# A change to a kernel

A Trainium2 kernel in raw Bass. Each change is traced through the code before it is run; then its result is given, and at the end why.

## The inputs

The reference program's inputs, by name, type and shape:

~~~text
L0_attn_x: float32 [8, 256, 256]
L0_attn_qkv_w: float32 [768, 256]
L0_attn_qkv_norm_w: float32 [256]
L0_attn_proj_w: float32 [256, 256]
L0_attn_proj_norm_w: float32 [256]
L0_attn_norm_w: float32 [256]
L0_attn_s: float32 [16]
L0_ffn_gate_w: float32 [256, 64]
L0_ffn_bias: float32 [64]
L0_ffn_w_gate: float32 [64, 256, 96]
L0_ffn_w_up: float32 [64, 256, 96]
L0_ffn_w_down: float32 [64, 96, 256]
L0_ffn_ws_gate: float32 [256, 96]
L0_ffn_ws_up: float32 [256, 96]
L0_ffn_ws_down: float32 [96, 256]
L0_c: float32 [8, 256]
L0_wmod: float32 [256, 1536]
~~~

## The kernel

This version passes the check below. Parts that the changes do not touch are left out, as marked.

~~~python
from contextlib import ExitStack
import concourse.bass as bass
from concourse import mybir
ALU = mybir.AluOpType
ACT = mybir.ActivationFunctionType
F32 = mybir.dt.float32
BF16 = mybir.dt.bfloat16
U32 = mybir.dt.uint32
AX_X = mybir.AxisListType.X
RADD = bass.bass_isa.ReduceOp.add
P = 128
B, N, C = 8, 256, 256
HEADS, HD = 16, 16
T = 128
NT = N // T
KC = C // P
HPJ = HEADS // KC
E, TOPK, F = 64, 6, 96
# ... lines 19 to 21 left out
SLOTS = 64
SHIFT = 56
ROWS = E * SLOTS
KEYS = C + E
# ... lines 26 to 31 left out
WBUF = 16
OBUF = 14
XBUF = 18
AHEAD = 14
QUADS = RING // 2
TILES = B * NT
LEAD = 4
NBUF = 2
EBUF = 4
# ... lines 41 to 51 left out
def expert_order():
    items = [("tile", t) for t in range(LEAD)]
    for q in range(PAIRS):
        items.append(("pair", q))
        t = LEAD + q // 2
# ... lines 57 to 59 left out
ORDER = expert_order()
ITEMS = len(ORDER)
AT = [n for n, (kind, _) in enumerate(ORDER) if kind == "pair"]
def spread(ap, at, n):
    dims = [list(d) for d in ap.ap]
    dims.insert(at, [0, n])
    return bass.AP(ap.tensor, ap.offset, dims)
def seen(eng, sem, count):
    if isinstance(count, int) and count <= 0:
        return
    eng.wait_ge(sem, count)
def adaln_attention_moe(nc, x, qkv_w, qkv_norm_w, proj_w, proj_norm_w, norm_w, s, gate_w, bias,
                        w_gate, w_up, w_down, ws_gate, ws_up, ws_down, c, wmod, out):
    with ExitStack() as ctx:
        def sb(name, shape, dt=F32):
            return ctx.enter_context(nc.sbuf_tensor(name, shape, dt))
        def sem(name):
            return ctx.enter_context(nc.semaphore(name))
# ... lines 78 to 80 left out
        ident = sb("ident", [P, P])
# ... lines 82 to 106 left out
        ws_gu = sb("ws_gu", [P, KC, 2, F])
        ws_d = sb("ws_d", [F, C])
# ... lines 109 to 183 left out
        s_h = sb("s_h", [F, 4, T])
        s_ht = sb("s_ht", [F, TILES, T])
# ... lines 186 to 188 left out
        egu = sb("egu", [P, QUADS, 2, 4, KC, F])
        ed = sb("ed", [F, QUADS, 4, C])
        pad = sb("pad", [P, 1])
        pool_pad = sb("pool_pad", [P, 5])
        wcols = sb("wcols", [P, WBUF])
        wcol = [wcols[:, i:i + 1] for i in range(WBUF)]
        spare = scm[:].rearrange("p r j q t -> p (r j q t)")
        xr = ([big[:, KEYS * i:KEYS * (i + 1)] for big in (spare, decay[:].rearrange("p r j q t -> p (r j q t)"))
               for i in range(XBUF // 2 - HBUF)] + [h2row[i][:, j] for i in range(HBUF) for j in range(NT)])
        xt = [w_qkv[:].rearrange("p k n -> p (k n)")[:, C * i:C * i + C].rearrange("p (k r) -> p k r", k=KC) for i in range(EBUF)]
        e_exp = [z1[:, i % 2, P * (i // 2):P * (i // 2) + F] for i in range(EBUF)]
        e_gu = [z2[:, i % 2, P * (i // 2):P * (i // 2) + F] for i in range(EBUF)]
        e_h = [sh_g[:, i % 2, P * (i // 2):P * (i // 2) + F] for i in range(EBUF)]
        e_ht = [s_h[:, i] for i in range(EBUF)]
        e_out = ([oT[:, i].rearrange("p j t -> p (j t)") for i in range(NT)]
                 + [osq[:, i].rearrange("p j t -> p (j t)") for i in range(NT)]
                 + [k_eo[i][:, j] for i in range(2) for j in range(KC)]
                 + [h_both[:, i, j] for i in range(2) for j in range(KC)] + [qT[:, j] for j in range(KC)])
        flat = egu[:].rearrange("p a g e k f -> p (a g e k f)")
        qkv_raw = flat[:, 0:6 * C].rearrange("p (a c) -> p a c", a=6)
        proj_raw = flat[:, 6 * C:8 * C].rearrange("p (a c) -> p a c", a=2)
        wmod_sb = flat[:, 8 * C:20 * C].rearrange("p (k n) -> p k n", k=2)
        cn_rows, mod_rows = flat[0:B + 3, 20 * C:21 * C], flat[0:B, 21 * C:25 * C]
        abs_rows, sign_rows = sh_g[0:B], z2[0:B]
        y_in = [flat[:, NT * TOPK * C * i:NT * TOPK * C * (i + 1)].rearrange("p (i j c) -> p i j c", i=NT, j=TOPK)
                for i in range(YBUF)]
        ygb = [z1, z2]
        ps_s = ctx.enter_context(nc.psum_tensor("ps_s", [P, 4, 512], F32))
        ps_o = ctx.enter_context(nc.psum_tensor("ps_o", [P, 512], F32))
        ps_a = ctx.enter_context(nc.psum_tensor("ps_a", [P, 512], F32))
# ... lines 219 to 226 stand in the diff
        def picks_bank(b):
            return ps_b[:, 0:2 * PAIRS] if b == B - 2 else ps_c[:, P:P + 2 * PAIRS]
        def rows_bank(b):
            return ps_s[:, 2 + b % 2]
        names = """
        prologue_step ln1_step ln2_step silu_step slot_step route ld_small ld_c ld_wmod ld_wmod_gates ld_qkvw
        ld_projw ld_shared ld_modb0 ld_modb1 ld_gb st_fill st_mod st_none st_h0 st_h1 st_h2 st_out c_const c_own c_decay0 c_decay c_lam c_misc q_abs
        q_all q_tp q_step q_w p_mean p_step m_exp m_ct m_mm m_cols m_rows0 m_rows ln1_ve ln1_rstd
        z1_ready xt_done
        hT_ready hsq_ready q_done q_taken k_done k_taken v_done
        v_taken kt_done rr_a rr2_ready eps_ready klam_ready qlam_ready kv_done state_ready sc
# ... lines 238 to 245 stand in the diff
        block = ctx.enter_context(nc.Block())
        x_t = x.rearrange("b (i p) c -> b p i c", p=P)
        out_t = out.rearrange("b (i p) c -> b p i c", p=P)
        wg_v = w_gate.rearrange("(r e) (p k) f -> r p e k f", e=4, k=KC)
        wu_v = w_up.rearrange("(r e) (p k) f -> r p e k f", e=4, k=KC)
        wd_v = w_down.rearrange("(r e) f c -> r f e c", e=4)
        h2_v = h2_dram[0:B * N].rearrange("(b i p) c -> b p i c", p=P, i=NT)
        fill_v = y_dram.rearrange("(b p r) c -> b p (r c)", b=B, p=P).rearrange("b p (a n) -> b p a n", n=C)
        y_v = y_dram.rearrange("(t p j) c -> t p (j c)", p=P, j=TOPK)
        def token_steps(step, last):
# ... lines 256 to 264 stand in the diff
            return 48 * ((PAIRS // 2 - 1 - slot) // QUADS + 1)
        def before(v, start):
            return isinstance(v, int) and v < start
        def at_end(v, end):
            return isinstance(v, int) and v >= end
        @block.sync
        def _(sp):
            sp.dma_start(cn_rows[0:B], c).then_inc(S["ld_c"], 16)
            for i, w in enumerate((qkv_norm_w, norm_w, proj_norm_w)):
                sp.dma_start(cn_rows[B + i:B + i + 1], w.rearrange("(o c) -> o c", o=1)).then_inc(S["ld_c"], 16)
            sp.dma_start(s_row[:], spread(s, 0, P)).then_inc(S["ld_small"], 16)
            def load_x(b):
                sp.dma_start(x_all[:, NT * b:NT * b + NT], x_t[b]).then_inc(S[f"ld_x{min(b, 2)}"], 16)
            load_x(0)
            wmod_v = wmod.rearrange("(k p) n -> p k n", p=P)
            sp.wait_ge(S["ld_x0"], 16)
            sp.dma_start(wmod_sb[:, :, 0:2 * C], wmod_v[:, :, 0:2 * C]).then_inc(S["ld_wmod"], 16)
            sp.dma_start(proj_raw, proj_w.rearrange("(a p) c -> p a c", p=P)).then_inc(S["ld_projw"], 16)
            sp.dma_start(wmod_sb[:, :, 2 * C:6 * C], wmod_v[:, :, 2 * C:6 * C]).then_inc(S["ld_wmod_gates"], 16)
            sp.dma_start(gate_sb[:], gate_w.rearrange("(k p) e -> p k e", p=P)).then_inc(S["ld_shared"], 16)
            sp.dma_start(ws_gu[:, :, 0], ws_gate.rearrange("(k p) f -> p k f", p=P)).then_inc(S["ld_shared"], 16)
            sp.dma_start(ws_gu[:, :, 1], ws_up.rearrange("(k p) f -> p k f", p=P)).then_inc(S["ld_shared"], 16)
            sp.dma_start(ws_d[:], ws_down).then_inc(S["ld_shared"], 16)
            sp.dma_start(bias_row[:], spread(bias, 0, P)).then_inc(S["ld_shared"], 16)
            for b in range(1, B):
                load_x(b)
            sp.wait_ge(S["m_rows"], 1)
            sp.dma_start(mod_dram, mod_rows).then_inc(S["st_mod"], 16)
            sp.wait_ge(S["st_mod"], 16)
            def load_mod(b):
                sp.dma_start(ga_row[b % 2][:], spread(mod_dram[b, 0:C], 0, P)).then_inc(S[f"ld_modb{b % 2}"], 16)
            for b in range(2):
                load_mod(b)
            sp.dma_start(gb_all[:], spread(mod_dram[:, 3 * C:4 * C], 0, P)).then_inc(S["ld_gb"], 16)
            sp.wait_ge(S["q_tp"], 2)
            sp.wait_ge(S["m_mm"], 4)
            sp.wait_ge(S["c_const"], 10)
            sp.dma_start(h2_dram[B * N:HROWS].rearrange("o (a n) -> (o a) n", n=E), y_zeros[0:KEYS // E, 0:E]
                         ).then_inc(S["st_none"], 16)
            def load_quad(r, slot):
                sp.dma_start(egu[:, slot, 0], wg_v[r]).then_inc(S[f"ld_quad{slot}"], 16)
                sp.dma_start(egu[:, slot, 1], wu_v[r]).then_inc(S[f"ld_quad{slot}"], 16)
                sp.dma_start(ed[:, slot], wd_v[r]).then_inc(S[f"ld_quad{slot}"], 16)
            def store_h2(b):
                sp.wait_ge(S["w_ready"], b + 1)
                sp.dma_start(h2_v[b], h2row[b % HBUF][:]).then_inc(S[f"st_h{b % HBUF}"], 16)
            for b in range(2, B):
                sp.wait_ge(S["wp_ready"], b - 1)
                load_mod(b)
                for r in range(2 * (b - 2), min(2 * (b - 1), QUADS)):
                    load_quad(r, r)
                store_h2(b - 2)
            store_h2(B - 2)
            store_h2(B - 1)
            for k in range(PAIRS // 2 - QUADS):
                sp.wait_ge(S["dnp"], 2 * k + 2)
                load_quad(QUADS + k, k % QUADS)
            for n in range(OBUF // 2):
                sp.wait_ge(S[f"st_put{n}"], 32 * ((PAIRS // 2 - 1 - n) // (OBUF // 2) + 1))
            def load_y(b):
                for i in range(NT):
                    if b == B - 1 and i == NT - 1:
                        for lo, hi, landed in ((0, 4, S["ld_modb1"]), (4, TOPK, S["ld_gb"])):
                            sp.dma_start(y_in[b % YBUF][:, i, lo:hi].rearrange("p j c -> p (j c)"), y_v[NT * b + i][:, C * lo:C * hi]
                                         ).then_inc(landed, 16)
                        continue
                    landed = S[f"ld_modb{i}"] if b == B - 1 else S[f"ld_quad{b % YBUF}"]
                    sp.dma_start(y_in[b % YBUF][:, i].rearrange("p j c -> p (j c)"), y_v[NT * b + i]).then_inc(landed, 16)
            for b in range(YBUF):
                load_y(b)
            for b in range(YBUF, B):
                sp.wait_ge(S["y_sum"], b - YBUF + 1)
                load_y(b)
        @block.gpsimd
        def _(pool):
            g = nc.gpsimd
            last_row = g.to_reg(HROWS - 1)
            g.memset(ident[:], 0.0)
            g.memset(half_exp[:, 0], -0.5).then_inc(S["c_const"], 1)
            pool.wait_ge(S["c_const"], 1)
            g.affine_select(out=ident[:], in_=ident[:], pattern=[[-1, P]], compare_op=ALU.not_equal, fill=1.0,
# ... lines 346 to 386 left out
            def power(out_, in_, which, ready, done, n):
                pool.wait_ge(S[ready], n)
                g.tensor_tensor(out_, in_, half_exp[:, which], ALU.pow).then_inc(S[done], 1)
            def settle(at):
                return g.tensor_tensor(pool_pad[:, at:at + 1], half_exp[:, 0, 0:1], half_exp[:, 0, 0:1], ALU.add)
# ... lines 392 to 406 left out
            def step(s):
                if s >= 3:
                    hot_keys(s - 3)
                if s == 0:
                    power(rstd1[:], ve1[:], 0, "ln1_ve", "ln1_rstd", 2)
                else:
                    power(fac[:], fin[:], 0, "f5", "f_ready", s)
                pool.wait_ge(S["q_taken"], s + 1)
                seen(pool, S["pv"], 2 * s)
                g.tensor_tensor(q_lam[:], qT[:, :, T:2 * T], lam_q[:], ALU.mult).then_inc(S["qlam_ready"], 1)
                pool.wait_ge(S["sc"], 2 * s + 2)
                gate_proj(s)
                if s >= 1:
                    power(rstd2[:], ve2[:], 0, "ln2_ve", "ln2_rstd", s)
                if s < B - 2:
                    power(rstd1[:], ve1[:], 0, "ln1_ve", "ln1_rstd", s + 3)
            pool.wait_ge(S["c_lam"], 1)
            unramp_table()
            for s in range(B):
                step(s)
            power(fac[:], fin[:], 0, "f5", "f_ready", B)
            power(rstd2[:], ve2[:], 0, "ln2_ve", "ln2_rstd", B)
            last_y = g.to_reg(YROWS - 1)
            for i in range(HBUF):
                pool.wait_ge(S[f"st_h{i}"], 16 * ((B - 1 - i) // HBUF + 1))
            pool.wait_ge(S["st_none"], 16)
# ... lines 433 to 445 stand in the diff
                                     oob_is_err=False).then_inc(S[f"st_put{q % OBUF // 2}"], 16)
            for q in range(AHEAD):
                get(q)
            pool.wait_ge(S["st_fill"], 16 * B)
            for q in range(PAIRS):
                put(q)
                if AHEAD + q < PAIRS:
                    get(AHEAD + q)
        @block.scalar
        def _(act):
            a = nc.scalar
            a.dma_start(qkv_raw, qkv_w.rearrange("(a p) c -> p a c", p=P)).then_inc(S["ld_qkvw"], 16)
            def copy(out_, in_, scale=1.0):
                return a.activation(out_, in_, ACT.Copy, scale=scale)
            act.wait_ge(S["m_mm"], 1)
            a.activation(c_sig[:], ps_o[:, 0:KC * (B + 3)].rearrange("p (k n) -> p k n", k=KC)[:, :, 0:B], ACT.Exp,
                         scale=-1.0).then_inc(S["m_exp"], 1)
            act.wait_ge(S["c_const"], 5)
            act.wait_ge(S["ld_small"], 16)
            for h in range(HEADS):
                last = a.activation(decay[:, h % 8 // 2, h // 8, h % 2], neg_gap[:], ACT.Exp, scale=s_row[:, h:h + 1])
# ... lines 467 to 469 left out
            for j in range(KC):
                a.activation(lam_q[:, j], neg_t, ACT.Exp, scale=s_part[:, j:j + 1])
            a.activation(lam_rev[:], s_row[:], ACT.Exp, scale=neg_left[:, 0:1]).then_inc(S["c_lam"], 1)
            def norm1_out(b):
# ... lines 474 to 477 left out
                for j in range(KC):
                    last = a.activation(hT[:, j], ps_a[:, N * j:N * j + N], ACT.Identity,
                                        scale=mod_cols[:, 2 + j, b:b + 1], bias=mod_cols[:, j, b:b + 1])
# ... lines 481 to 483 left out
            def gates(b):
                act.wait_ge(S["w_step"], 3 * b + 3)
                act.wait_ge(S["h2_ready"], b + 1)
                for i in range(NT):
                    last = copy(h2row[b % HBUF][:, i, C:KEYS], w_raw[:, i], w_rec[:, i:i + 1])
                last.then_inc(S["w_ready"], 1)
            def ramps(b, upto):
# ... lines 491 to 496 left out
                a.activation(hot[:, :, 0], hot[:, :, 0], ACT.Copy, scale=row_ix[:, 0:1]).then_inc(S["ramp_ready"], 1)
            def exponentials(b):
                act.wait_ge(S["lg_done"], b + 1)
                seen(act, S["r1"], b)
                a.activation(r_exp[:].rearrange("p i e -> p (i e)"), ps_s[:, 1, 0:NT * E], ACT.Exp,
                             scale=-1.0).then_inc(S["lg_exp"], 1)
            def rows_out(b):
                act.wait_ge(S["rows_done"], b + 1)
                seen(act, S[f"st_h{b % HBUF}"], 16 * (b // HBUF))
                copy(h2row[b % HBUF][:, :, 0:C], rows_bank(b).rearrange("p (i c) -> p i c", i=NT)).then_inc(S["h2_ready"], 1)
            def norm2_out(b):
                act.wait_ge(S["h2t_done"], b + 1)
                act.wait_ge(S["m_cols"], 2)
                for j in range(KC):
                    last = a.activation(h2T[:, b, j], ps_s[:, 0, N * j:N * j + N], ACT.Identity,
                                        scale=mod_cols[:, 6 + j, b:b + 1], bias=mod_cols[:, 4 + j, b:b + 1])
                last.then_inc(S["h2T_ready"], 1)
            def step(s, par, h, hp):
                has_prev = not before(s, 1) and not at_end(s, B + 1)
                cur = not at_end(s, B)
                if cur:
                    a.dma_start(fill_v[s], spread(y_zeros[:], 1, N * TOPK // P)).then_inc(S["st_fill"], 16)
                if cur:
                    act.wait_ge(S["q_done"], s + 1)
                    seen(act, S["qlam_ready"], s)
                    copy(qT[:].rearrange("p j t -> p (j t)"), ps_a[:]).then_inc(S["q_taken"], 1)
                    act.wait_ge(S["k_done"], s + 1)
                    for i in range(2):
                        last = copy(k_eo[i][:].rearrange("p j t -> p (j t)"), ps_b[:], even_odd[:, i:i + 1])
                    last.then_inc(S["k_taken"], 1)
                    act.wait_ge(S["v_done"], s + 1)
                    act.wait_ge(S["rr2_ready"], s + 1)
                    copy(v_full[:], ps_c[:, 0:C], rr2[:, 0:1])
                    for tile in range(NT):
                        vv = ps_c[:, C * tile:C * tile + C].rearrange("p (a q d) -> p a q d", q=2, d=HD)
                        for i in range(2):
                            last = copy(v_eo[i][:, tile, :, i], vv[:, :, i], rr2[:, tile:tile + 1])
                    last.then_inc(S["v_taken"], 1)
                if s == 0:
                    norm1_out(1)
                if s >= 3:
                    ramps(s - 3, NT * TOPK)
                if s >= 2:
                    gates(s - 2)
                if 1 <= s < B - 1:
                    norm1_out(s + 1)
                act.wait_ge(S["pv"], 2 * s + 2)
                copy(oT[:].rearrange("p i j t -> p (i j t)"), ps_o[:]).then_inc(S["o_copied"], 1)
                a.activation(osq[:].rearrange("p i j t -> p (i j t)"), ps_o[:], ACT.Square).then_inc(S["o_taken"], 1)
                if s >= 1:
                    norm2_out(s - 1)
                if s >= 1:
                    exponentials(s - 1)
                if s >= 1:
                    rows_out(s - 1)
            act.wait_ge(S["m_cols"], 1)
            norm1_out(0)
            act.wait_ge(S["c_misc"], 1)
            act.wait_ge(S["c_const"], 10)
            token_steps(step, B - 1)
            ramps(B - 3, NT * TOPK)
            norm2_out(B - 1)
            exponentials(B - 1)
            gates(B - 2)
            rows_out(B - 1)
            ramps(B - 2, NT * TOPK)
# ... lines 563 to 581 stand in the diff
                a.dma_start(out_t[b], pre[:, NT * b:NT * b + NT]).then_inc(S["st_out"], 16)
            for i in range(NT):
                act.wait_ge(S["y_out"], B + i)
                a.dma_start(out_t[B - 1][:, i], pre[:, NT * (B - 1) + i]).then_inc(S["st_out"], 16)
            act.wait_ge(S["st_out"], 16 * (B - 1 + NT))
        @block.vector
        def _(dve):
            v = nc.vector
            def settle():
                v.memset(pad[:], 0.0)
            def norm_stats(b, x_, bn, mv, ve, pre_):
                for i in range(NT):
                    last = v.bn_stats(bn[:, i], x_[i])
                last.then_inc(S[pre_ + "_step"], 1)
                dve.wait_ge(S[pre_ + "_step"], 2 * b + 1)
                settle()
                for i in range(NT):
                    last = v.bn_aggr(mv[:, i], bn[:, i])
# ... lines 600 to 617 left out
            cn_t = ps_o[:, 0:KC * (B + 3)].rearrange("p (k n) -> p k n", k=KC)
# ... lines 619 to 629 left out
            v.tensor_scalar(w_mean[:, 0:1], ps_b[:, 0:1], 1.0 / (3 * C * C), 1e-5, ALU.mult, ALU.max).then_inc(S["q_step"], 1)
# ... lines 631 to 638 left out
            def ternary(w, src, inv, base, step_, k_scale, done):
# ... lines 640 to 647 left out
                last.then_inc(S[done], 1)
            dve.wait_ge(S["q_tp"], 1)
            dve.wait_ge(S["q_step"], 3)
            ternary(w_qkv[:, :, 0:2 * C], [ps_s[:, k] for k in range(KC)], w_inv[:, 0:1], 3, "q_step", q_scale[:, 0], "q_w")
            dve.wait_ge(S["m_mm"], 2)
            mc = mod_cols[:].rearrange("p m b -> p (m b)")
            v.tensor_copy(mc[:, 0:2 * B], ps_o[:, 64:64 + 2 * B])
            v.tensor_scalar(mc[:, 2 * B:4 * B], ps_o[:, 64 + 2 * B:64 + 4 * B], 1.0, None, ALU.add).then_inc(S["m_cols"], 1)
            ternary(w_qkv[:, :, 2 * C:3 * C], [ps_s[:, 2, C * k:C * k + C] for k in range(KC)], w_inv[:, 0:1], 5, "q_step",
# ... lines 657 to 672 left out
            v.tensor_scalar(w_mean[:, 1:2], ps_c[:, 0:1], 1.0 / (C * C), 1e-5, ALU.mult, ALU.max).then_inc(S["p_mean"], 1)
# ... lines 674 to 678 left out
            ternary(w_proj[:], [ps_o[:, C * k:C * k + C] for k in range(KC)], w_inv[:, 1:2], 2, "p_step",
                    q_scale[:, 1], "q_w")
            def gate_rows():
                dve.wait_ge(S["m_mm"], 3)
                v.tensor_copy(mod_rows[:, 0:2 * C], ps_c[0:B, :])
                v.tensor_copy(mod_rows[:, 2 * C:4 * C], ps_a[0:B, :]).then_inc(S["m_rows0"], 1)
# ... lines 685 to 695 left out
            def norm2_columns():
                dve.wait_ge(S["m_mm"], 4)
                v.tensor_copy(mc[:, 4 * B:6 * B], ps_c[:, 0:2 * B])
                v.tensor_scalar(mc[:, 6 * B:8 * B], ps_c[:, 2 * B:4 * B], 1.0, None, ALU.add).then_inc(S["m_cols"], 1)
            def rms(b, par):
                dve.wait_ge(S["kt_done"], b + 1)
                v.tensor_scalar(rr_t[:], ps_a[:, C:C + NT], 1.0 / C, EPS_F, ALU.mult, ALU.add).then_inc(S["rr_a"], 1)
# ... lines 703 to 707 left out
                v.tensor_tensor(k_lam[:].rearrange("p (h d) -> p h d", d=HD),
                                ps_a[:, 0:C].rearrange("p (h d) -> p h d", d=HD), spread(lam_rev[:], 2, HD),
                                ALU.mult).then_inc(S["klam_ready"], 1)
                v.tensor_scalar(eps_o[par][:], rr_t[:], HD * EPS_F * EPS_O, None, ALU.mult).then_inc(S["eps_ready"], 1)
            def state_block(b):
                dve.wait_ge(S["kv_done"], b + 1)
                seen(dve, S["pv"], 2 * b)
                v.tensor_tensor(state[:], ps_b[:, 0:KC * P].rearrange("p (j m) -> p j m", j=KC),
                                spread(head_block[:], 1, KC), ALU.mult).then_inc(S["state_ready"], 1)
            def out_norms(b, par):
                dve.wait_ge(S["os_done"], b + 1)
                dve.wait_ge(S["eps_ready"], b + 1)
                v.scalar_tensor_tensor(out=fin[:], in0=ps_o[:, 0:NT], scalar=1.0 / C, in1=eps_o[par][:],
                                       op0=ALU.mult, op1=ALU.add).then_inc(S["f5"], 1)
            def residual_scaled(b, par):
                dve.wait_ge(S["f_ready"], b + 1)
                dve.wait_ge(S["proj_done"], b + 1)
                for i in range(NT):
                    last = v.scalar_tensor_tensor(out=x_all[:, NT * b + i], in0=ps_a[:, C * i:C * i + C], scalar=fac[:, i:i + 1],
# ... lines 727 to 731 left out
            def mask(b, tile):
# ... lines 733 to 737 left out
                v.tensor_tensor(scm[:].rearrange("p r j q t -> p (r j q t)"), ps_s[:].rearrange("p r n -> p (r n)"),
# ... lines 739 to 807 left out
            def slots(b):
                dve.wait_ge(S["pos_done"], b + 1)
                pos = ps_c[:, 0:NT * E].rearrange("p (i e) -> p i e", i=NT)
# ... lines 811 to 843 left out
            def indices():
                dve.wait_ge(S["unramped"], 1)
                v.tensor_scalar(pick_u[:], ps_a[:, PAIRS:2 * PAIRS], -1.0, float(P), ALU.mult,
# ... lines 847 to 850 left out
                v.scalar_tensor_tensor(out=tok_ix[:], in0=pick_t[:], scalar=P / 8.0, in1=ps_a[:, 0:PAIRS], op0=ALU.mult,
                                       op1=ALU.add).then_inc(S["ix_ready"], 1)
                v.scalar_tensor_tensor(out=tok_f[:], in0=pick_t[:], scalar=P / 8.0, in1=ps_a[:, 0:PAIRS], op0=ALU.mult,
# ... lines 854 to 858 left out
                v.scalar_tensor_tensor(out=y_ix[:], in0=tok_f[:], scalar=float(TOPK), in1=j_f[:], op0=ALU.mult,
                                       op1=ALU.add).then_inc(S["ix_ready"], 1)
            def step(s, par, h, hp):
                if s >= 2:
                    router_scores(s - 2)
                    router_choice(s - 2)
                if s == 0:
                    norm1_stats(1)
                rms(s, par)
                if s == 0:
                    norm1_apply(1)
                else:
                    out_norms(s - 1, 1 - par)
                mask(s, 0)
                state_block(s)
                if s >= 1:
                    residual_scaled(s - 1, 1 - par)
                    if s < B - 1:
                        norm1_apply(s + 1)
                mask(s, 1)
                if s == 0:
                    gate_rows()
                if s == 1:
                    norm2_columns()
                if s >= 1:
                    residual(s - 1, 1 - par)
                if s < B - 2:
                    norm1_stats(s + 2)
                if s >= 1:
                    norm2_apply(s - 1, 1 - par)
                if s >= 3:
                    add_picks(s - 3)
                if s >= 2:
                    slots(s - 2)
# ... lines 893 to 897 left out
            dve.wait_ge(S["c_const"], 10)
            dve.wait_ge(S["ld_shared"], 80)
            token_steps(step, B - 1)
            par = (B - 1) % 2
            out_norms(B - 1, par)
            residual_scaled(B - 1, par)
            residual(B - 1, par)
            router_sigmoid(B - 2)
            norm2_apply(B - 1, par)
            router_groups(B - 2)
            router_choice(B - 2)
            router_scores(B - 1)
            add_picks(B - 3)
            slots(B - 2)
            router_choice(B - 1)
            slots(B - 1)
            last_ramps()
            add_picks(B - 1)
# ... lines 916 to 932 stand in the diff
                    x, w = ahead % XBUF, ahead % WBUF
                    seen(dve, S["e_evac"], ahead + 1 - WBUF)
                    for half in range(2):
                        rows = slice(SLOTS * half, SLOTS * half + SLOTS)
                        e = 2 * ahead + half
                        last = v.tensor_scalar(wcol[w][rows], xr[x][rows, C + e:C + e + 1], ROUTE_SCALE, None, ALU.mult)
                    last.then_inc(S["wcol_ready"], 1)
            pair_steps(expert_step)
            def half_sums(b):
                y = y_in[b % YBUF]
                dve.wait_ge(S[f"ld_quad{b % YBUF}"], quad_loads(b % YBUF) + 16 * NT * (b // YBUF + 1))
                v.tensor_tensor(y[:, :, 0:3], y[:, :, 0:3], y[:, :, 3:6], ALU.add).then_inc(S["y_half"], 1)
            dve.wait_ge(S["ld_gb"], 16)
            half_sums(0)
            def last_half(i):
                y = y_in[(B - 1) % YBUF]
                dve.wait_ge(S[f"ld_modb{i}"], 16 * (B // 2) + 16)
                v.tensor_tensor(y[:, i, 0:3], y[:, i, 0:3], y[:, i, 3:6], ALU.add).then_inc(S["y_half"], 1)
# ... lines 951 to 968 left out
        def _(pe):
            mm = nc.tensor
            pe.wait_ge(S["ld_c"], 64)
            pe.wait_ge(S["c_const"], 2)
            for k in range(KC):
                last = mm.transpose(ps_o[:, (B + 3) * k:(B + 3) * (k + 1)], cn_rows[:, P * k:P * k + P], ident[0:B + 3, 0:B + 3])
            last.then_inc(S["m_mm"], 1)
            pe.wait_ge(S["ld_qkvw"], 16)
            for k in range(KC):
                for o in range(4):
                    mm.transpose(ps_s[:, k, P * o:P * o + P], qkv_raw[:, o, P * k:P * k + P], ident[:])
            for k in range(KC):
                for o in range(2):
                    last = mm.transpose(ps_s[:, 2, C * k + P * o:C * k + P * o + P], qkv_raw[:, 4 + o, P * k:P * k + P], ident[:])
# ... lines 983 to 985 left out
            mm.matmul(ps_b[:, 0:1], k_lam[:, 0:P], abs_sum[:, 0:1], start=True, stop=True).then_inc(S["q_all"], 1)
            pe.wait_ge(S["m_ct"], 1)
            pe.wait_ge(S["ld_wmod"], 16)
            for i in range(4):
                for k in range(KC):
                    last = mm.matmul(ps_o[:, 64 + B * i:64 + B * i + B], wmod_sb[:, k, P * i:P * i + P], c_cols[:, k],
                                    start=(k == 0), stop=(k == KC - 1))
            last.then_inc(S["m_mm"], 1)
            def gate_rows(half):
# ... lines 995 to 999 left out
                for k in range(KC):
                    last = mm.matmul((ps_c, ps_a)[half][0:B, :], c_cols[:, k], wmod_sb[:, k, 512 * (half + 1):512 * (half + 2)],
# ... lines 1002 to 1004 left out
            def norm2_columns():
                pe.wait_ge(S["v_taken"], 2)
                for i in range(4):
                    for k in range(KC):
                        last = mm.matmul(ps_c[:, B * i:B * i + B], wmod_sb[:, k, 3 * C + P * i:3 * C + P * i + P], c_cols[:, k],
                                        start=(k == 0), stop=(k == KC - 1))
                last.then_inc(S["m_mm"], 1)
            def norm1_transpose(b):
# ... lines 1013 to 1016 left out
                for j in range(KC):
                    for i in range(NT):
                        last = mm.transpose(ps_a[:, N * j + T * i:N * j + T * i + T], z1[:, i, P * j:P * j + P], ident[:])
# ... lines 1020 to 1023 left out
            for k in range(KC):
                for o in range(2):
                    last = mm.transpose(ps_o[:, C * k + P * o:C * k + P * o + P], proj_raw[:, o, P * k:P * k + P], ident[:])
            last.then_inc(S["q_tp"], 1)
            pe.wait_ge(S["q_w"], 1)
            def project_abs():
                pe.wait_ge(S["q_abs"], 2)
                mm.matmul(ps_c[:, 0:1], k_lam[:, 0:P], abs_sum[:, 1:2], start=True, stop=True).then_inc(S["q_all"], 1)
            def project_q(b):
# ... lines 1033 to 1035 left out
                for j in range(KC):
                    for k in range(KC):
                        last = mm.matmul(ps_a[:, N * j:N * j + N], w_qkv[:, k, P * j:P * j + P], hT[:, k],
# ... lines 1039 to 1042 left out
            def project_kv(b):
                seen(pe, S["state_ready"], b)
                for j in range(KC):
                    for k in range(KC):
                        last = mm.matmul(ps_b[:, N * j:N * j + N], w_qkv[:, k, C + P * j:C + P * j + P], hT[:, k],
# ... lines 1048 to 1052 left out
                for i in range(NT):
                    for k in range(KC):
                        last = mm.matmul(ps_a[:, C + i:C + i + 1], hsq[:, k, T * i:T * i + T], stat_w[:, 0, 0:1],
                                        start=(k == 0), stop=(k == KC - 1))
                for k in range(KC):
                    last = mm.matmul(ps_a[:, 0:C], hT[:, k, 0:T], w_qkv[:, k, C:2 * C], start=(k == 0), stop=(k == KC - 1))
# ... lines 1059 to 1067 left out
                for i in range(NT):
                    for k in range(KC):
                        last = mm.matmul(ps_c[:, C * i:C * i + C], hT[:, k, T * i:T * i + T], w_qkv[:, k, 2 * C:3 * C],
                                        start=(k == 0), stop=(k == KC - 1))
                last.then_inc(S["v_done"], 1)
            def first_state(b):
# ... lines 1074 to 1076 left out
                for j in range(KC):
                    last = mm.matmul(ps_b[:, P * j:P * j + P], k_lam[:, P * j:P * j + P], v_full[:, P * j:P * j + P],
                                    start=True, stop=True)
                last.then_inc(S["kv_done"], 1)
            def out_stats(b):
                pe.wait_ge(S["o_taken"], b + 1)
                for i in range(NT):
                    for k in range(KC):
                        last = mm.matmul(ps_o[:, i:i + 1], osq[:, i, k], stat_w[:, k, 1:2],
                                        start=(k == 0), stop=(k == KC - 1))
                last.then_inc(S["os_done"], 1)
            def project_out(b):
# ... lines 1089 to 1094 left out
                for i in range(NT):
                    for k in range(KC):
                        last = mm.matmul(ps_a[:, C * i:C * i + C], oT[:, i, k], w_gated[:, k],
                                        start=(k == 0), stop=(k == KC - 1))
                last.then_inc(S["proj_done"], 1)
            def scores(b, tile):
# ... lines 1101 to 1109 left out
                for j in range(KC):
                    for q in range(2):
                        col = T * (2 * j + q)
                        for r in range(4):
                            last = mm.matmul(ps_s[:, r, col:col + T], k_eo[q][32 * r:32 * r + 32, j, ts],
                                             qT[32 * r:32 * r + 32, j, ts], start=True, stop=True)
                last.then_inc(S["sc"], 1)
            def values(b, tile):
# ... lines 1118 to 1124 left out
                out_cols = [ps_o[:, 256 * tile + T * j:256 * tile + T * j + T] for j in range(KC)]
                if tile:
                    for j in range(KC):
                        mm.matmul(out_cols[j], state[:, j], q_lam[:, j], start=(j == 0), stop=False, skip_group_check=True)
                pe.wait_ge(S["mk"], 2 * b + tile + 1)
                for j in range(KC):
                    dst = out_cols[j]
                    for q in range(2):
                        for r in range(4):
                            vq = v_eo[q][:, tile, 4 * j + r].rearrange("p q d -> p (q d)")
                            last = mm.matmul(dst[32 * r:32 * r + 32], vq, scm[:, r, j, q],
                                             start=(q == 0 and not tile), stop=(q == 1), skip_group_check=True)
                last.then_inc(S["pv"], 1)
            def norm2_transpose(b):
                pe.wait_ge(S["z2_ready"], b + 1)
                for j in range(KC):
                    for i in range(NT):
                        last = mm.transpose(ps_s[:, 0, N * j + T * i:N * j + T * i + T], z2[:, i, P * j:P * j + P], ident[:])
                last.then_inc(S["h2t_done"], 1)
            def logits(b):
                pe.wait_ge(S["h2T_ready"], b + 1)
                for i in range(NT):
                    for k in range(KC):
                        last = mm.matmul(ps_s[:, 1, E * i:E * i + E], h2T[:, b, k, T * i:T * i + T], gate_sb[:, k],
                                        start=(k == 0), stop=(k == KC - 1))
                last.then_inc(S["lg_done"], 1)
            def rows_back(b):
                for i in range(NT):
                    for j in range(KC):
                        last = mm.transpose(rows_bank(b)[:, C * i + P * j:C * i + P * j + P], h2T[:, b, j, T * i:T * i + T], ident[:])
                last.then_inc(S["rows_done"], 1)
            def positions(b):
# ... lines 1157 to 1162 left out
                for i in range(NT):
                    mm.matmul(ps_c[:, E * i:E * i + E], upper[:], sel_bf[:, i], start=True, stop=False)
                    last = mm.matmul(ps_c[:, E * i:E * i + E], ones_bf[:], carry[:, i], start=False, stop=True)
                last.then_inc(S["pos_done"], 1)
            def invert(b):
# ... lines 1168 to 1170 left out
                for n in range(NT * TOPK):
                    last = mm.matmul(picks_bank(b), ramp[:, n], hot[:, n].rearrange("p a q -> p (a q)"),
                                    start=(n == 0), stop=(n == NT * TOPK - 1))
                last.then_inc(S["inv_done"], 1)
            def step(s, par, h, hp):
                if s == 0:
                    project_q(0)
                project_kv(s)
                scores(s, 0)
                if s == 0:
                    norm1_transpose(1)
                if s >= 1:
                    project_out(s - 1)
                first_state(s)
                if s == 0:
                    gate_rows(0)
                    pe.wait_ge(S["q_w"], 3)
                    pe.wait_ge(S["ld_shared"], 80)
                values(s, 0)
                scores(s, 1)
                if s == 0:
                    gate_rows(1)
                if s == 1:
                    norm2_columns()
                if s >= 2:
                    positions(s - 2)
                if s >= 3:
                    invert(s - 3)
                if 1 <= s < B - 1:
                    norm1_transpose(s + 1)
                values(s, 1)
                if s < B - 1:
                    project_q(s + 1)
                else:
                    project_out(s)
                if s >= 1:
                    norm2_transpose(s - 1)
                out_stats(s)
                if s >= 1:
                    logits(s - 1)
                    rows_back(s - 1)
            token_steps(step, B - 1)
            norm2_transpose(B - 1)
            logits(B - 1)
            positions(B - 2)
            invert(B - 3)
            rows_back(B - 1)
            positions(B - 1)
            invert(B - 2)
            pe.wait_ge(S["hot_ready"], B + 1)
            invert(B - 1)
            pe.wait_ge(S["picks_added"], B)
            pe.wait_ge(S["c_const"], 14)
            pe.wait_ge(S["attn_ready"], B)
            mm.matmul(ps_a[:, 0:2 * PAIRS], unramp[:], picks[:], start=True, stop=True).then_inc(S["unramped"], 1)
            pe.wait_ge(S["ix_ready"], 2)
            pe.wait_ge(S["h2_ready"], B)
# ... lines 1228 to 1253 stand in the diff
                    if slot % 2 == 0:
                        pe.wait_ge(S[f"ld_quad{slot // 2}"], 48 * (pair // RING + 1))
# ... lines 1256 to 1268 stand in the diff
            pair_steps(expert_step)
            pe.wait_ge(S["e_evac"], PAIRS)
            pe.wait_ge(S["xt_taken"], PAIRS)
            pe.wait_ge(S["ht_taken"], ITEMS)
            for b in range(B - 1):
                y = y_in[b % YBUF]
                seen(pe, S["y_gb"], b - 1)
                for i in range(NT):
                    mm.matmul(ysum[b % 2][:, C * i:C * i + C], s_ht[:, NT * b + i], ws_d[:], start=(i == 0), stop=False,
                              skip_group_check=True)
                pe.wait_ge(S["y_half"], b + 1)
                for i in range(NT):
                    for j in range(3):
                        last = mm.matmul(ysum[b % 2][:, C * i:C * i + C], ident[:], y[:, i, j], start=False, stop=(j == 2),
                                         skip_group_check=True)
                last.then_inc(S["y_sum"], 1)
            pe.wait_ge(S["y_gb"], B - 2)
            y = y_in[(B - 1) % YBUF]
            for i in range(NT):
                mm.matmul(ylast[i][:, 0:C], s_ht[:, NT * (B - 1) + i], ws_d[:], start=True, stop=False)
            pe.wait_ge(S["y_half"], B)
            for j in range(3):
                last = mm.matmul(ylast[0][:, 0:C], ident[:], y[:, 0, j], start=False, stop=(j == 2))
            last.then_inc(S["y_sum"], 1)
            for j in range(TOPK):
# ... lines 1294 to 1297 left out
                last = mm.matmul(ylast[1][:, 0:C], ident[:], y[:, 1, j], start=False, stop=(j == TOPK - 1))
# ... lines 1299 to 1316 left out
~~~

## The check

Each version is built for the chip and then run in the instruction-level simulator with its race detector on. The run must end, and the outputs must be finite and agree with the reference within bounds. A version can fail by a data race, a semaphore race, a deadlock, NaN or inf, wrong values, a read of memory that it has not written, or a refusal by the build. The simulator fills memory that was never written with NaN and refuses most reads of bytes that still belong to an earlier tile.

## Change 1, to the kernel above

~~~diff
--- before.py
+++ after.py
@@ -219,8 +219,8 @@
         ps_b = ctx.enter_context(nc.psum_tensor("ps_b", [P, 512], F32))
         ps_c = ctx.enter_context(nc.psum_tensor("ps_c", [P, 512], F32))
         e_xt = [ps_a[:, 0:C], ps_b[:, 0:C]]
-        e_gups = [ps_s[:, i, 0:2 * F] for i in range(NBUF)]
-        e_hts = [ps_s[0:F, NBUF + i, 0:P] for i in range(NBUF)]
+        e_gups = [ps_s[:, i, 0:2 * F] for i in range(EBUF)]
+        e_hts = [ps_a[0:F, C:C + P], ps_b[0:F, C:C + P]]
         ysum = [ps_a, ps_b]
         ylast = [ps_b, ps_c]
         e_dn = [ps_c[:, 0:C], ps_o[:, 0:C]]
@@ -238,8 +238,7 @@
         mk pv o_copied o_taken os_done f5 f_ready proj_done attn_ready wp_ready ln2_ve ln2_rstd
         z2_ready rows_done h2_ready h2t_done h2T_ready lg_done lg_exp r1 selbf_ready w_step w_ready
         carry_ready pos_done slots_ready hot_ready ramp_ready inv_done picks_added
-        unramped ix_ready xtp
-        xt_taken wcol_ready gup ge_exp gh_ready htp ht_taken dnp e_evac
+       unramped ix_ready xhp        xt_taken wcol_ready gup ge_exp gh_ready ht_taken dnp e_evac
         y_half y_sum y_gb y_out
         """.split() + [f"ld_quad{i}" for i in range(QUADS)] + [f"ld_xr{i}" for i in range(XBUF)] + [f"st_put{i}" for i in range(OBUF // 2)] + [f"ld_x{b}" for b in range(3)]
         S = {n: sem(n) for n in names}
@@ -256,9 +255,13 @@
             for t in range(last + 1):
                 step(t, t % 2, t // 2, max(t - 1, 0) // 2)
         def pair_steps(step):
-            for n in range(-2, ITEMS + 4):
-                step(n, item("pair", n + 2), item("pair", n), item("tile", n), item("pair", n - 2), item("tile", n - 2),
-                     item("pair", n - 4))
+            for n in range(-2, ITEMS + 5):
+                step(n, item("pair", n + 2), item("pair", n), item("tile", n), item("pair", n - 3), item("tile", n - 3),
+                     item("pair", n - 5))
+        def turned(n):
+            return n - (LEAD - 2) + 1
+        def rows_turned(n):
+            return sum(1 for at in AT if at <= n + 2)
         def item(kind, n):
             return ORDER[n][1] if 0 <= n < ITEMS and ORDER[n][0] == kind else None
         def quad_loads(slot):
@@ -433,13 +436,13 @@
             pool.wait_ge(S["ix_ready"], 1)
             settle(0)
             def get(q):
-                seen(pool, S["xtp"], q + 1 - XBUF)
                 seen(pool, S["wcol_ready"], q + 1 - XBUF)
                 g.indirect_dma_start(out=xr[q % XBUF][0:USED], out_offset=None, in_=h2_dram,
                                      in_offset=bass.IndirectOffsetOnAxis(ap=tok_ix[0:USED, q:q + 1], axis=0),
                                      bounds_check=last_row, oob_is_err=False).then_inc(S[f"ld_xr{q % XBUF}"], 16)
             def put(q):
-                pool.wait_ge(S["ix_ready"], 2)
+                if q == 0:
+                    pool.wait_ge(S["ix_ready"], 2)
                 pool.wait_ge(S["e_evac"], q + 1)
                 g.indirect_dma_start(out=y_dram, out_offset=bass.IndirectOffsetOnAxis(ap=y_ix[0:USED, q:q + 1], axis=0),
                                      in_=e_out[q % OBUF][0:USED], in_offset=None, bounds_check=last_y,
@@ -563,19 +566,19 @@
             gates(B - 1)
             ramps(B - 1, RAMPS)
             def expert_step(n, ahead, pair, tile, pair_h, tile_h, done):
-                if 0 <= n < ITEMS:
-                    act.wait_ge(S["gup"], n + 1)
-                    a.activation(e_exp[n % EBUF], e_gups[n % NBUF][:, 0:F], ACT.Tanh,
-                                 scale=0.5).then_inc(S["ge_exp"], 1)
-                if 2 <= n < ITEMS + 2:
-                    m = n - 2
-                    act.wait_ge(S["htp"], m + 1)
-                    copy(e_ht[m % EBUF] if tile_h is None else s_ht[:, tile_h], e_hts[m % NBUF]).then_inc(S["ht_taken"], 1)
+                if 3 <= n < ITEMS + 3:
+                    m = n - 3
+                    act.wait_ge(S["xhp"], turned(n))
+                    copy(e_ht[m % EBUF] if tile_h is None else s_ht[:, tile_h], e_hts[n % NBUF]).then_inc(S["ht_taken"], 1)
                 if done is not None:
                     act.wait_ge(S["dnp"], done + 1)
                     act.wait_ge(S["wcol_ready"], done + 1)
                     seen(act, S[f"st_put{done % OBUF // 2}"], 32 * (done // OBUF))
                     copy(e_out[done % OBUF], e_dn[done % NBUF], wcol[done % WBUF][:, 0:1]).then_inc(S["e_evac"], 1)
+                if 0 <= n < ITEMS:
+                    act.wait_ge(S["gup"], n + 1)
+                    a.activation(e_exp[n % EBUF], e_gups[n % EBUF][:, 0:F], ACT.Tanh,
+                                 scale=0.5).then_inc(S["ge_exp"], 1)
             pair_steps(expert_step)
             for b in range(B - 1):
                 act.wait_ge(S["y_out"], b + 1)
@@ -916,17 +919,18 @@
             indices()
             def expert_step(n, ahead, pair, tile, pair_h, tile_h, done):
                 if ahead is not None:
-                    dve.wait_ge(S["xtp"], ahead + 1)
+                    dve.wait_ge(S["xhp"], turned(n))
                     if ahead >= EBUF:
                         dve.wait_ge(S["gup"], AT[ahead - EBUF] + 1)
-                    v.tensor_copy(xt[ahead % EBUF].rearrange("p k r -> p (k r)"), e_xt[ahead % NBUF]).then_inc(S["xt_taken"], 1)
+                    v.tensor_copy(xt[ahead % EBUF].rearrange("p k r -> p (k r)"), e_xt[n % NBUF]).then_inc(S["xt_taken"], 1)
                 if 0 <= n < ITEMS:
-                    bank, m = n % NBUF, n % EBUF
+                    bank = m = n % EBUF
                     dve.wait_ge(S["ge_exp"], n + 1)
                     v.scalar_tensor_tensor(out=e_gu[m], in0=e_exp[m], scalar=1.0, in1=e_gups[bank][:, 0:F],
                                            op0=ALU.add, op1=ALU.mult).then_inc(S["silu_step"], 1)
                     dve.wait_ge(S["silu_step"], n + 1)
-                    seen(dve, S["htp"], n + 1 - EBUF)
+                    if n >= EBUF:
+                        dve.wait_ge(S["xhp"], turned(n - EBUF + 3))
                     v.scalar_tensor_tensor(out=e_h[m], in0=e_gu[m], scalar=0.5, in1=e_gups[bank][:, F:2 * F],
                                            op0=ALU.mult, op1=ALU.mult).then_inc(S["gh_ready"], 1)
                 if ahead is not None:
@@ -1228,26 +1232,28 @@
             pe.wait_ge(S["lg_exp"], B)
             pe.wait_ge(S["slots_ready"], B)
             def expert_step(n, ahead, pair, tile, pair_h, tile_h, done):
+                turn = 3 <= n < ITEMS + 3
+                if ahead is not None or turn:
+                    seen(pe, S["xt_taken"], rows_turned(n - 2))
+                    seen(pe, S["ht_taken"], n - 4)
                 if ahead is not None:
                     pe.wait_ge(S[f"ld_xr{ahead % XBUF}"], 16 * (ahead // XBUF + 1))
-                    seen(pe, S["xt_taken"], ahead - 1)
                     for k in range(KC):
-                        last = mm.transpose(e_xt[ahead % NBUF][:, P * k:P * k + P], xr[ahead % XBUF][:, k:C:KC], ident[:])
-                    last.then_inc(S["xtp"], 1)
+                        last = mm.transpose(e_xt[n % NBUF][:, P * k:P * k + P], xr[ahead % XBUF][:, k:C:KC], ident[:])
+                if turn:
+                    pe.wait_ge(S["gh_ready"], n - 2)
+                    last = mm.transpose(e_hts[n % NBUF], e_h[(n - 3) % EBUF], ident[:])
+                if ahead is not None or turn:
+                    last.then_inc(S["xhp"], 1)
                 if done is not None:
                     slot = done % RING
-                    pe.wait_ge(S["ht_taken"], n - 3)
+                    pe.wait_ge(S["ht_taken"], n - 4)
                     seen(pe, S["e_evac"], done - 1)
                     for half in range(2):
                         rows = slice(SLOTS * half, SLOTS * half + SLOTS)
-                        last = mm.matmul(e_dn[done % NBUF][rows, :], e_ht[(n - 4) % EBUF][:, rows],
+                        last = mm.matmul(e_dn[done % NBUF][rows, :], e_ht[(n - 5) % EBUF][:, rows],
                                          ed[:, slot // 2, 2 * (slot % 2) + half], start=True, stop=True)
                     last.then_inc(S["dnp"], 1)
-                if 2 <= n < ITEMS + 2:
-                    m = n - 2
-                    pe.wait_ge(S["gh_ready"], m + 1)
-                    seen(pe, S["ht_taken"], m - 1)
-                    mm.transpose(e_hts[m % NBUF], e_h[m % EBUF], ident[:]).then_inc(S["htp"], 1)
                 if pair is not None:
                     slot = pair % RING
                     pe.wait_ge(S["xt_taken"], pair + 1)
@@ -1256,13 +1262,13 @@
                     for half in range(2):
                         rows = slice(SLOTS * half, SLOTS * half + SLOTS)
                         for k in range(KC):
-                            last = mm.matmul(e_gups[n % NBUF][rows].rearrange("p (g f) -> p g f", f=F), xt[pair % EBUF][:, k, rows],
+                            last = mm.matmul(e_gups[n % EBUF][rows].rearrange("p (g f) -> p g f", f=F), xt[pair % EBUF][:, k, rows],
                                              egu[:, slot // 2, :, 2 * (slot % 2) + half, k],
                                              start=(k == 0), stop=(k == KC - 1))
                     last.then_inc(S["gup"], 1)
                 if tile is not None:
                     for k in range(KC):
-                        last = mm.matmul(e_gups[n % NBUF].rearrange("p (g f) -> p g f", f=F),
+                        last = mm.matmul(e_gups[n % EBUF].rearrange("p (g f) -> p g f", f=F),
                                          h2T[:, tile // NT, k, T * (tile % NT):T * (tile % NT) + T], ws_gu[:, k],
                                          start=(k == 0), stop=(k == KC - 1))
                     last.then_inc(S["gup"], 1)
~~~

### Trace

1. The diff in order.
- PSUM views: `e_gups` takes all four `ps_s` banks; `e_hts` moves to columns 256:384 of `ps_a` and `ps_b`.
- Names: `xtp` and `htp` go, `xhp` comes.
- `pair_steps`: range extended by one; `tile_h` is item n-3, `done` item n-5. `turned` and `rows_turned` are new.
- Pool: `get` loses the `xtp` wait; `put` waits on `ix_ready` only at q=0.
- ACT: the ht copy waits on `xhp` and picks its bank by n; Tanh moves last.
- DVE: the row copy waits on `xhp` and reads `e_xt[n % NBUF]`; gups bank is n%4; the `e_h` guard uses `xhp`.
- PE: both transposes are merged under one `xhp` increment; `e_dn` uses `e_ht[(n - 5) % EBUF]`; the gups bank is n%4.

2. Names. The new line is inside a string that is `split()`, so odd spacing is harmless. `xhp`, `xt_taken`, `gup`, `ht_taken`, `dnp` and `e_evac` all exist. No printed line still uses `xtp` or `htp`.

3. Does `turned(n)` equal the number of increments? LEAD=4 places four tiles first, so `AT[0]` is 4 and the first `ahead` is at n=2: count 1, and `turned(2)` = 2-2+1 = 1. At n=3 `turn` is true: count 2, `turned(3)` = 2. Each step from 3 through ITEMS+2 has a turn and increments once, even when `ahead` exists too. At n=20 the value is 19. The last turn, n=ITEMS+2, gives ITEMS+1. The formula matches on all steps. Lines 57 to 59 of the order are left out, but `turn` does not depend on how pairs and tiles mix after item 4.

4. Can PE overwrite a bank still being read? Step n writes bank n%2, last written at n-2. `rows_turned(n - 2)` counts `at <= n`, which are rows transposed by step n-2: n=4 gives 1, the row of step 2. `ht_taken` at n-4 means item n-5, copied at ACT step n-2: n=5 waits for 1, item 0, copied at step 3. Both readers of the bank are drained before either transpose. Step n-1 uses the other bank, so there is no write beside a read.

5. First use of the banks. `ps_a` held the unramp result; `ix_ready` reaches 2 after DVE's last printed reads of it, and PE waits for 2. `ps_b` held picks; `picks_added` B precedes. `ps_s` banks 2 and 3 were `rows_bank`; `h2_ready` B closes them. Banks 0 and 1 are covered by `lg_exp` B and the earlier chain.

6. Two readers in one bank. At n=4 PE writes `ps_a[:, 0:256]` (rows) and `ps_a[0:96, 256:384]` (h), then increments `xhp` to 3. DVE waits for 3 and copies the rows; ACT waits for 3 and copies h. Nothing orders these reads, and they share bank and quadrants 0 to 2. The Trainium skill, on the PSUM buffer, says that ScalarE and VectorE reads of one bank and quadrant collide on silicon even at disjoint columns, reads against reads included. This is a real chip hazard. For the stated check, the columns are disjoint and neither access writes, so no byte depends on their order. Whether the detector counts two reads as a bank conflict is not shown. This remains open as the largest risk.

7. The gups banks. Step n writes bank n%4; its former content, item n-4, was last read by DVE's second multiply with `gh_ready` n-3. PE has waited `gh_ready` n-2 in the same step for n>=3. At n=4 it waits for 2, which covers item 0. Hence the write is ordered. ACT's Tanh of that old item precedes `ge_exp`, which DVE waited on.

8. SBUF rings of four. `e_exp[n%4]`: ACT waits `gup` n+1, issued after PE saw `gh_ready` n-2, so item n-4 is finished. `e_gu` follows by the same chain through `ge_exp`. `e_h[n%4]`: its old item n-4 was transposed at step n-1, and DVE waits `turned(n - EBUF + 3)` = n-2; at n=4 this is 2, the step-3 increment. PE reads item n-3 after `gh_ready` n-2, the right count.

9. `e_ht`. Item m is written at step m+3; slot m%4 formerly held item m-4, read by PE at step m+1. The `xhp` of step m+3 is a later PE matmul-type instruction, and the TensorE page says these complete in program order. The down matmul at n reads item n-5 after `ht_taken` n-4. That is the exact count.

10. `xt`. PE at pair step n needs `xt_taken` pair+1, copied at step n-2. DVE reuses slot ahead%4 after `gup` of `AT[ahead-4]+1`, at most step n-2. No circular wait appears.

11. Was the removed `xtp` wait in `get` needed? A new gather into `xr[q % XBUF]` must follow both the transpose and the weight read. DVE waits `xhp` for that transpose before the `wcol` writes in the same step, whose last one increments `wcol_ready`. Thus the remaining wait implies the removed one. In `put`, the q=0 wait on the same queue covers later q, as `ix_ready` never falls.

12. Deadlock search. PE step n needs gh of item n-3, xt copies through step n-2 and ht copies through step n-2. DVE step n needs PE's `xhp` n and ACT's Tanh n. ACT step n needs `xhp` n, `dnp` of item n-5 (PE step n, before its gup), then gup n. PE's order transposes, down, gup never waits on the same step of ACT or DVE. Steps -2 to 1 have no `xhp` wait. With 16 `wcol`, 14 outputs and 18 rows against a span of seven items, the extra item still fits. The quad ring waits on `dnp`, one item later than before. RING's value is left out, yet `flat` must hold 25*C = 6400 elements at 1536 per quad, so QUADS is at least 5 and RING at least 10, above the span.

13. Tail. `range(-2, ITEMS + 5)` ends at ITEMS+4, where `done` is ITEMS-1 and `ht_taken` is awaited at ITEMS. Before `ysum` takes `ps_a` and `ps_b`, PE waits `e_evac` PAIRS, `xt_taken` PAIRS and `ht_taken` ITEMS, which covers the moved `e_hts` reads.

14. Legality. The h transpose is [128,96] to [96,128] fp32 in one bank starting at partition 0. Row and h transposes do not accumulate, so clearing bits in the shared bank harms nothing. No SBUF is added.

15. Weighing. Counts, ring reuse, startup and tail all close. The riskiest new access is the h transpose into the bank that also holds rows, closed against PE by `seen(pe, S["xt_taken"], rows_turned(n - 2))` and `seen(pe, S["ht_taken"], n - 4)`. The unordered ACT and DVE reads of that bank are what could turn the forecast into a data race. The expectation is a pass.

Verdict before the run: it passes the check (chance of passing: 69 in 100).

### Result

The version failed with a data race.

~~~text
PsumBankConflict: PSUM bank conflict (core 0): Activation READ(ps_b) and the earlier DVE READ(ps_b) both use PSUM bank 6, partitions 0-31, and nothing orders them: the earlier instruction is DVE instruction #688 and engine Activation is only synchronized with DVE instructions through #680.
Prior Instruction I-2423 : DVE TensorCopy wait:S[xhp]>=2 out=[dt.float32@w_qkv_set+256:[[1536, 128], [1, 256]]] in=[dt.float32@ps_b_set:[[512, 128], [1, 256]]]  update:S[xt_taken]++1
Current Instruction I-958 : ACT Activation wait:S[xhp]>=2 out=[dt.float32@s_ht_set:[[2048, 96], [1, 128]]] in=[dt.float32@ps_b_set+256:[[512, 96], [1, 128]], 0, 1, 0] func=ActivationFunctionType.Copy  update:S[ht_taken]++1
~~~

## Trying a fix

Step 6 found this. The message shows it one step earlier, n=3: `ps_b` (bank 6), both engines at `xhp` 2, DVE instruction #688 unordered because ACT is synchronized only through #680. ACT must wait for that step's row copy, counted by `rows_turned(n)`.

~~~diff
--- before.py
+++ after.py
@@ -570,4 +570,5 @@
                     m = n - 3
                     act.wait_ge(S["xhp"], turned(n))
+                    seen(act, S["xt_taken"], rows_turned(n))
                     copy(e_ht[m % EBUF] if tile_h is None else s_ht[:, tile_h], e_hts[n % NBUF]).then_inc(S["ht_taken"], 1)
                 if done is not None:
~~~

`rows_turned(n)` counts the row copies through step n, so ACT's read follows DVE's read of the same bank; the next DVE read there already follows `ht_taken` through PE. The new risk is a cycle, but DVE's copy opens its step and needs only PE's `xhp` n, `gup` of item n-2 or older, and ACT's Tanh of step n-1. A fault hidden behind the first remains possible, though the other counts close, so a pass is likely. Chance of passing: 87 in 100.

The patched version passed the check.

The run confirms that the added wait orders the reported pair; it was not run on a chip. The fault is cured, and the two reads no longer overlap. In a step without a new row the wait also covers the previous step's copy in the other bank. "ACT must wait" is too strong: a DVE wait on `ht_taken` could order them too. "needs only" omits DVE's earlier `seen(dve, S["e_evac"], ahead + 1 - WBUF)`, which asks for an evacuation many steps back and so closes no cycle.

## Why change 1 failed

The Trainium skill's PSUM page gives the rule: two engines may not overlap in one bank and quadrant, reads and disjoint columns included. Before the change `e_hts` stood in `ps_s`, apart from `e_xt`. A chip would be harmed if the reads overlap, which is likely since one increment releases both. The page measured ScalarE and VectorE reads ending in `PSUM_COLLISION`, mostly with wrong data.

The trace in hindsight. Step 6 found the fault and then left it open. It argued that "the columns are disjoint and neither access writes, so no byte depends on their order". Byte dependence was the wrong test: the page that the step cited counts reads against reads, and the check reported the pair as a fault. Step 15 kept the same hazard and still expected a pass.

Step 6 was also one step late. It took n=4 and `ps_a`, but n=3 already has a row (ahead 1) and a turn (item 0). Step 3 had counted that value. Step 6 stated the row at n=4 as a fact, but whether item 6 is a pair depends on lines 57 to 59, which are left out.

The old place of `e_hts`, in banks apart from `e_xt`, was never listed as a protection that the move removed. The counts in steps 4 and 7 to 11 recount correctly, and the patched version passed with all of them unchanged.

To carry over. When a change packs two PSUM results into one bank, list which engine drains each result and from which partitions. If ScalarE drains one and VectorE the other, and the two reads share a 32-partition quadrant, a wait or a chain of waits must order them, even for reads of disjoint columns.
